# A change to a kernel

A Trainium2 kernel in Tile for eight cores. Each change is traced through the code before it is run; then its result is given, and at the end why.

## The inputs

From the reference program:

~~~python
kernel_name = 'mk_decoder_postln_d1_seqx_r8_f606eb'
~~~

The reference program's inputs, by name, type and shape, before any split over the cores:

~~~text
x: bfloat16 [1, 1024, 128]
ctx_1024: bfloat16 [1, 6404, 128]
L0_attn_qkv_w: bfloat16 [128, 384]
L0_attn_qkv_b: bfloat16 [384]
L0_attn_proj_w: bfloat16 [128, 128]
L0_attn_proj_b: bfloat16 [128]
L0_ffn_gate_w: bfloat16 [8, 128]
L0_ffn_w13_weight: bfloat16 [8, 512, 128]
L0_ffn_w2_weight: bfloat16 [8, 128, 256]
~~~

## The kernel

This version passes the check below.

~~~python
from contextlib import ExitStack
import concourse.bass as bass
from concourse import mybir
from concourse.masks import make_identity
F32 = mybir.dt.float32
F32R = mybir.dt.float32r
F16 = mybir.dt.float16
BF16 = mybir.dt.bfloat16
AF = mybir.ActivationFunctionType
ALU = mybir.AluOpType
AX = mybir.AxisListType
ET = mybir.EngineType
PSUM = bass.MemoryType.PSUM
N = 1024
F = 6404
FM = 6400
NCH = 51
E = 8
SCALE = 8.0 ** -0.5
BETA = 0.89
def input_shard_spec():
    return {}
def kernel(tc, ins, outs):
    nc = tc.nc
    x, ctx = ins["x"], ins["ctx_1024"]
    out = outs[0]
    with (
        tc.tile_pool(name="const", bufs=1) as cp,
        tc.tile_pool(name="work", bufs=1) as wp,
        tc.tile_pool(name="pp", bufs=3) as pp,
        tc.tile_pool(name="gp", bufs=5) as gp,
        tc.tile_pool(name="po", bufs=2, space=PSUM) as po,
        tc.tile_pool(name="pm", bufs=2, space=PSUM) as pm,
        tc.manual_schedule(engines={ET.PE, ET.Activation, ET.DVE, ET.Pool}),
        ExitStack() as es,
    ):
        ps_cm = tc.tile_pool(name="ps", bufs=2, space=PSUM)
        ps = ps_cm.__enter__()
        def mtile(shape, dt=F32, name="m"):
            return pm.tile(shape, dt, name=name, tag="m")
        pid = nc.vector.partition_id()
        xT = cp.tile([128, 1, N], BF16, name="xT")
        nc.sync.dma_start_transpose(out=xT[:], in_=x[0])
        wqkv = cp.tile([128, 384], BF16, name="wqkv")
        nc.scalar.dma_start(out=wqkv[:], in_=ins["L0_attn_qkv_w"][:, :])
        bq = cp.tile([1, 384], BF16, name="bq")
        nc.scalar.dma_start(out=bq[:], in_=ins["L0_attn_qkv_b"][:].unsqueeze(0))
        wpj = cp.tile([128, 128], BF16, name="wpj")
        bp = cp.tile([1, 128], BF16, name="bp")
        bvc = cp.tile([128, 1], BF16, name="bvc")
        gw = cp.tile([128, 8], BF16, name="gw")
        ctxT = cp.tile([128, 1, NCH * 128], BF16, name="ctxT")
        ctxb = cp.tile([128, NCH, 128], BF16, name="ctxb")
        w13T = cp.tile([128, 1, E * 512], BF16, name="w13T")
        w2T = cp.tile([128, 2, E * 128], BF16, name="w2T")
        nc.sync.dma_start_transpose(out=ctxT[:, :, 0:FM], in_=ctx[0, 0:FM])
        nc.sync.dma_start(out=wpj[:], in_=ins["L0_attn_proj_w"][:, :])
        nc.sync.dma_start(out=bp[:], in_=ins["L0_attn_proj_b"][:].unsqueeze(0))
        nc.sync.dma_start(out=bvc[:], in_=ins["L0_attn_qkv_b"][256:384].unsqueeze(1))
        for k in range(5):
            nc.sync.dma_start(
                out=ctxb[:, 10 * k:10 * k + 10, :],
                in_=ctx[0, 1280 * k:1280 * (k + 1)].rearrange("(c p) h -> p c h", p=128),
            )
        idf = cp.tile([128, 128], F32, name="idf")
        make_identity(nc, idf[:])
        tiny = cp.tile([1, 2], F32, name="tiny")
        nc.vector.memset(tiny[:], 0.0)
        warm = cp.tile([128, 256], BF16, name="warm")
        nc.vector.memset(warm[:], 0.0)
        v3 = wp.tile([128, 8, 16, 32], BF16, name="v3")
        nc.gpsimd.memset(v3[:, :, :, 16:32], 1.0)
        nc.scalar.activation(tiny[:, 0:1], tiny[:, 1:2], AF.Exp)
        wt = ps.tile([128, 2, 512], F32, name="wt", tag="s")
        for k in range(13):
            nc.tensor.matmul(wt[:, 0, 0:256], lhsT=warm[:, 0:128], rhs=warm[:, 0:256], start=True, stop=True)
        dirs = cp.tile([128, 2, 8], F32, name="dirs")
        dtmp = [dirs[:, 0], cp.tile([128, 8], F32, name="dt0")[:], cp.tile([128, 8], F32, name="dt1")[:], dirs[:, 1]]
        nc.vector.tensor_reduce(out=dirs[:, 0], in_=idf[:].rearrange("p (g d) -> p d g", d=8), axis=AX.X, op=ALU.add)
        g16 = cp.tile([128, 16], F32, name="g16")
        nc.vector.tensor_reduce(out=g16[:], in_=idf[:].rearrange("p (g d) -> p g d", d=8), axis=AX.X, op=ALU.add)
        for b in range(3):
            a = dtmp[b].rearrange("p (x s y) -> p x s y", s=2, y=1 << b)
            r = dtmp[b + 1].rearrange("p (x s y) -> p x s y", s=2, y=1 << b)
            nc.gpsimd.tensor_add(r[:, :, 0], a[:, :, 0], a[:, :, 1])
            nc.gpsimd.tensor_sub(r[:, :, 1], a[:, :, 0], a[:, :, 1])
        nc.gpsimd.tensor_scalar(dirs[:, 1], dirs[:, 1], 8.0 ** -0.5, None, ALU.mult)
        hb = cp.tile([128, 2, 4, 16], F32, name="hb")
        g4 = g16[:].rearrange("p (t l i) -> p t l i", t=2, l=2)
        dflat = dirs[:].rearrange("p s m -> p (s m)")
        for t in range(2):
            nc.gpsimd.tensor_mul(hb[:, t], dflat.unsqueeze(1).to_broadcast([128, 4, 16]),
                                 g4[:, t, 0, :].unsqueeze(2).to_broadcast([128, 4, 16]))
        lmk = cp.tile([128, 1], F32, name="lmk")
        nc.vector.tensor_reduce(out=lmk[:], in_=g4[:, :, 1, :], axis=AX.XY, op=ALU.add)
        m4 = cp.tile([128, 4], F32, name="m4")
        nc.vector.tensor_reduce(out=m4[:], in_=g4.rearrange("p t l i -> p i t l"), axis=AX.XY, op=ALU.add)
        nml = cp.tile([128, 1], F32, name="nml")
        nc.vector.tensor_scalar_mul(nml[:], lmk[:], -1.0)
        m0 = cp.tile([128, 1], F32, name="m0")
        nc.vector.tensor_scalar(m0[:], lmk[:], -1.0, 1.0, ALU.mult, ALU.add)
        g8 = cp.tile([128, 8], F32, name="g8")
        nc.vector.tensor_reduce(out=g8[:], in_=idf[:].rearrange("p (g m) -> p g m", m=16), axis=AX.X, op=ALU.add)
        bc = cp.tile([128, 2, 2, 4, 8], BF16, name="bc")
        nc.vector.memset(bc[:], 0.0)
        nc.vector.tensor_scalar_mul(bc[:, :, 1, :, 0], g8[:].rearrange("p (t i) -> p t i", t=2), -BETA / 128.0)
        m4f = cp.tile([128, 4, 128], BF16, name="m4f")
        nc.vector.tensor_copy(m4f[:], m4[:].unsqueeze(2).to_broadcast([128, 4, 128]))
        ones = cp.tile([1, 128], BF16, name="ones")
        nc.vector.memset(ones[:], 1.0)
        wq0 = cp.tile([128, 4, 2, 32], BF16, name="wq0")
        nc.vector.memset(wq0[:, :, 1, :], 0.0)
        bq0 = cp.tile([1, 4, 2, 32], BF16, name="bq0")
        nc.vector.memset(bq0[:], 0.0)
        ni0 = cp.tile([128, 128], BF16, name="ni0")
        nc.vector.tensor_scalar(ni0[:], idf[:], m0[:], -1.0, ALU.mult, ALU.mult)
        wk2 = cp.tile([128, 4, 2, 32], BF16, name="wk2")
        wq2 = cp.tile([128, 4, 2, 32], BF16, name="wq2")
        bq2 = cp.tile([1, 4, 2, 32], BF16, name="bq2")
        wq_v = wqkv[:, 0:128].rearrange("p (a c) -> p a c", a=4)
        wk_v = wqkv[:, 128:256].rearrange("p (a c) -> p a c", a=4)
        bq_v = bq[:, 0:128].rearrange("p (a c) -> p a c", a=4)
        for l in range(2):
            nc.vector.tensor_copy(wk2[:, :, l, :], wk_v)
            nc.vector.tensor_copy(wq2[:, :, l, :], wq_v)
            nc.scalar.copy(bq2[:, :, l, :], bq_v)
        nc.scalar.copy(bq0[:, :, 0, :], bq_v)
        def fl(t):
            return t[:].rearrange("p (u t) l c -> p u (t l c)", u=2)
        wk2f, wq2f, wq0f, bq2f, bq0f = fl(wk2), fl(wq2), fl(wq0), fl(bq2), fl(bq0)
        xo = cp.tile([128, 128], BF16, name="xo")
        nc.vector.tensor_copy(xo[:], xT[:, 0, :].rearrange("p (t r) -> p t r", r=8)[:, :, bass.ds(pid, 1)].rearrange("p t r -> p (t r)"))
        nc.vector.tensor_copy(wq0[:, :, 0, :], wq_v)
        onef = cp.tile([128, 128], F32, name="onef")
        mhalf = cp.tile([128, 1], F32, name="mhalf")
        idb = cp.tile([128, 128], BF16, name="idb")
        def late_constants():
            nc.gpsimd.memset(ctxb[:, 50, :], 0.0)
            nc.gpsimd.memset(ctxT[:, 0, FM:], 0.0)
            nc.gpsimd.memset(mhalf[:], -0.5)
            nc.gpsimd.memset(onef[:], 1.0)
            nc.gpsimd.tensor_copy(idb[:], idf[:])
            nc.sync.dma_start(out=ctxb[0:4, 50, :], in_=ctx[0, FM:F])
            with nc.allow_non_contiguous_dma(reason="four columns"):
                nc.sync.dma_start(out=ctxT[:, 0, FM:F], in_=ctx[0, FM:F].rearrange("a b -> b a"))
                nc.sync.dma_start(out=gw[:], in_=ins["L0_ffn_gate_w"][:, :].rearrange("e h -> h e"))
            nc.sync.dma_start_transpose(out=w13T[:], in_=ins["L0_ffn_w13_weight"].rearrange("e i h -> (e i) h"))
            nc.sync.dma_start_transpose(out=w2T[:], in_=ins["L0_ffn_w2_weight"].rearrange("e h i -> (e h) i"))
        kk = wp.tile([128, 2, N], BF16, name="kk")
        kk2 = wp.tile([128, 2, N], BF16, name="kk2")
        qq1 = wp.tile([128, 2, 4, 128], BF16, name="qq1")
        qq2 = wp.tile([128, 2, 4, 128], BF16, name="qq2")
        qh = [wp.tile([128, 128], BF16, name=f"qh{u}") for u in range(2)]
        aq = [wp.tile([128, 128], BF16, name=f"aq{u}") for u in range(2)]
        qz = [wp.tile([128, 128], BF16, name=f"qz{u}") for u in range(2)]
        wc = [wp.tile([128, 128], BF16, name=f"wc{u}") for u in range(2)]
        ma = [wp.tile([128, 1], F32, name=f"ma{u}") for u in range(2)]
        bcf = bc[:].rearrange("p t l i d -> p (t l i d)")
        hbf = hb[:].rearrange("p t i m -> p (t i m)")
        def kproj_mm(u, lo, hi):
            kp = mtile([128, hi - lo], name="kp")
            nc.tensor.matmul(kp[:], lhsT=wk2f[:, u, :], rhs=xT[:, 0, lo:hi], start=True, stop=True)
            return kp
        def khigh(kp, n, eng):
            kh = pp.tile([128, 512], BF16, name="kh")
            if eng is nc.scalar:
                nc.scalar.copy(kh[:, 0:n], kp[:])
            else:
                nc.vector.tensor_copy(kh[:, 0:n], kp[:])
            return kh
        def ksplit(u, lo, hi, kp, kh):
            n = hi - lo
            nc.vector.scalar_tensor_tensor(
                out=kk[:, u, lo:hi], in0=kh[:, 0:n], scalar=nml[:], in1=kp[:], op0=ALU.mult, op1=ALU.add)
            nc.gpsimd.tensor_scalar(kk2[:, u, lo:hi], kh[:, 0:n], m0[:], lmk[:], ALU.mult, ALU.add)
        def kproj(u, lo, hi):
            kp = kproj_mm(u, lo, hi)
            ksplit(u, lo, hi, kp, khigh(kp, hi - lo, nc.vector))
        def kscale(u, kp):
            nc.vector.tensor_reduce(out=ma[u][:], in_=kp[:], axis=AX.X, op=ALU.add, apply_absolute_value=True)
            nc.vector.tensor_scalar(wc[u][:], hbf, ma[u][:], None, ALU.mult)
        def vproj(b):
            vp = mtile([128, 4, 128], name="vp")
            for k in range(4):
                c = 4 * b + k
                nc.tensor.matmul(vp[:, k, :], lhsT=xT[:, 0, 128 * c:128 * (c + 1)], rhs=wqkv[:, 256:384], start=True, stop=True)
            vv = vp[:].rearrange("p c (h d) -> p c h d", d=8)
            sl = slice(4 * b, 4 * b + 4)
            nc.vector.tensor_copy(v3[:, sl, :, 0:8], vv)
            nc.vector.tensor_sub(v3[:, sl, :, 8:16], vv, v3[:, sl, :, 0:8])
        def qproj(u, pool):
            pq = pool.tile([128, 128], F32, name="pq", tag="o" if pool is po else "m")
            nc.tensor.matmul(pq[:], lhsT=wq2f[:, u, :], rhs=xo[:], start=True, stop=False)
            nc.tensor.matmul(pq[:], lhsT=bq2f[:, u, :], rhs=ones[:], start=False, stop=True)
            return pq
        def qsize(u, pool):
            hq = pool.tile([128, 128], F32, name="hq", tag="o" if pool is po else "m")
            nc.tensor.matmul(hq[:], lhsT=wc[u][:], rhs=qh[u][:], start=True, stop=True)
            nc.scalar.activation(aq[u][:], hq[:], AF.Abs)
        def zmat(u, pool):
            z = pool.tile([128, 128], F32, name="z", tag="o" if pool is po else "m")
            nc.tensor.matmul(z[:], lhsT=wq0f[:, u, :], rhs=xo[:], start=True, stop=False)
            nc.tensor.matmul(z[:], lhsT=bq0f[:, u, :], rhs=ones[:], start=False, stop=False)
            nc.tensor.matmul(z[:], lhsT=ni0[:], rhs=qh[u][:], start=False, stop=False)
            nc.tensor.matmul(z[:], lhsT=bcf, rhs=aq[u][:], start=False, stop=True)
            return z
        def expand(dst, src, u):
            nc.vector.tensor_mul(dst[:, u], src[u][:].unsqueeze(1).to_broadcast([128, 4, 128]), m4f[:])
        def S_half(s, u, c, w):
            a, b = ((kk, qq1), (kk2, qq2))[w]
            for t in range(2):
                nc.tensor.matmul(
                    s[:, t, :], lhsT=a[64 * t:64 * t + 64, u, 128 * c:128 * c + 128],
                    rhs=b[64 * t:64 * t + 64, u].rearrange("p i q -> p (i q)"),
                    start=(w == 0), stop=(w == 1))
        def S(u, c):
            s = ps.tile([128, 2, 512], F32, name="s", tag="s")
            S_half(s, u, c, 0)
            S_half(s, u, c, 1)
            return s
        def EXP(s):
            p = pp.tile([128, 2, 512], F16, name="p")
            nc.scalar.activation(p[:], s[:], AF.Exp, scale=SCALE)
            return p
        ops = [None, None]
        def PV(u, c, p):
            if c == 0:
                ops[u] = po.tile([128, 2, 128], F32, name="op", tag="o")
            for t in range(2):
                for i in range(4):
                    nc.tensor.matmul(
                        ops[u][32 * i:32 * i + 32, t, :], lhsT=v3[:, c, 8 * u + 4 * t + i, :],
                        rhs=p[:, t, 128 * i:128 * i + 128],
                        start=(c == 0 and t == 0), stop=(c == 7 and t == 1), skip_group_check=True)
        o = wp.tile([128, 128], F32, name="o")
        def epilogue(u):
            raw = [pp.tile([128, 128], F32, name=f"raw{t}") for t in range(2)]
            tp = mtile([128, 8, 32], name="tp")
            for t in range(2):
                nc.vector.tensor_copy(raw[t][:], ops[u][:, t])
                nc.tensor.transpose(tp[:, 4 * t:4 * t + 4, :], raw[t][:], idf[:])
            if u == 1:
                warm_up(2)
            rd = wp.tile([128, 8], F32, name=f"rd{u}")
            nc.vector.reciprocal(rd[:], tp[:, :, 16])
            t1 = pp.tile([128, 8, 8], F32, name="t1")
            nc.vector.tensor_reduce(out=t1[:], in_=tp[:, :, 0:16].rearrange("p h (s d) -> p h d s", s=2), axis=AX.X, op=ALU.add)
            nc.vector.tensor_mul(o[:, 64 * u:64 * u + 64].rearrange("p (h d) -> p h d", d=8), t1[:],
                                 rd[:].unsqueeze(2).to_broadcast([128, 8, 8]))
        spool = [ps, 1024]
        def warm_up(n):
            wt = spool[0].tile([128, spool[1]], F32, name="wt", tag="s")
            for k in range(n):
                nc.tensor.matmul(wt[:, 0:256], lhsT=warm[:, 0:128], rhs=warm[:, 0:256], start=True, stop=True)
        kp0 = kproj_mm(0, 0, 128)
        pq0 = qproj(0, po)
        kscale(0, kp0)
        kh0 = khigh(kp0, 128, nc.scalar)
        nc.scalar.copy(qh[0][:], pq0[:])
        ksplit(0, 0, 128, kp0, kh0)
        late_constants()
        qsize(0, pm)
        z0 = zmat(0, po)
        expand(qq1, qh, 0)
        nc.scalar.copy(qz[0][:], z0[:])
        kp0 = kproj_mm(0, 128, 512)
        kh0 = khigh(kp0, 384, nc.scalar)
        s_of, p_of = {}, {}
        s_of[0] = ps.tile([128, 2, 512], F32, name="s", tag="s")
        S_half(s_of[0], 0, 0, 0)
        expand(qq2, qz, 0)
        S_half(s_of[0], 0, 0, 1)
        ksplit(0, 128, 512, kp0, kh0)
        vproj(0)
        s_of[1] = S(0, 1)
        def q1():
            pq1 = qproj(1, pm)
            nc.scalar.copy(qh[1][:], pq1[:])
        def k1a():
            kp = kproj_mm(1, 0, 128)
            kh = khigh(kp, 128, nc.vector)
            kscale(1, kp)
            ksplit(1, 0, 128, kp, kh)
        def k1b():
            qsize(1, pm)
        def k1c():
            z1 = zmat(1, pm)
            nc.vector.tensor_copy(qz[1][:], z1[:])
        cs = wp.tile([128, 8], F32, name="cs")
        cjk = wp.tile([128, 1408], BF16, name="cjk")
        def cmax(k):
            nc.vector.tensor_reduce(out=cs[:, k:k + 1], in_=ctxb[:, 10 * k:10 * k + 10, :].rearrange("p c h -> p (c h)"),
                                    axis=AX.X, op=ALU.max, apply_absolute_value=True)
        def csquare():
            nc.scalar.activation(cjk[:], ctxb[:, 40:NCH, :].rearrange("p c h -> p (c h)"), AF.Square, accum_out=cs[:, 4:5])
        def cbound():
            c4 = wp.tile([128, 4], F32, name="c4")
            nc.vector.tensor_mul(c4[:], cs[:, 0:4], cs[:, 0:4])
            nc.vector.tensor_reduce(out=cs[:, 5:6], in_=c4[:], axis=AX.X, op=ALU.max)
            nc.vector.scalar_tensor_tensor(out=cs[:, 6:7], in0=cs[:, 5:6], scalar=128.0, in1=cs[:, 4:5], op0=ALU.mult, op1=ALU.add)
        units = [(u, c) for u in range(2) for c in range(8)]
        side = {
            0: lambda: kproj(0, 512, 1024),
            1: lambda: q1(),
            2: lambda: vproj(1),
            3: lambda: k1a(),
            4: lambda: (k1b(), expand(qq1, qh, 1)),
            5: lambda: (k1c(), kproj(1, 128, 512)),
            6: lambda: (expand(qq2, qz, 1), kproj(1, 512, 1024)),
            8: lambda: cmax(0),
            9: lambda: epilogue(0),
            10: lambda: cmax(1),
            11: lambda: cmax(2),
            12: lambda: cmax(3),
        }
        for n in range(16):
            p_of[n] = EXP(s_of[n])
            if n + 1 >= 2 and n + 1 < 16:
                s_of[n + 1] = S(*units[n + 1])
            if n >= 1:
                PV(*units[n - 1], p_of[n - 1])
            if n in side:
                side[n]()
        bvb = wp.tile([128, 128], BF16, name="bvb")
        nc.gpsimd.tensor_copy(bvb[:], bvc[:].to_broadcast([128, 128]))
        gwf = wp.tile([128, 8], F32, name="gwf")
        nc.gpsimd.tensor_copy(gwf[:], gw[:])
        PV(*units[15], p_of[15])
        csquare()
        warm_up(2)
        epilogue(1)
        y = po.tile([128, 128], F32, name="y", tag="o")
        nc.tensor.matmul(y[:], lhsT=xo[:], rhs=idb[:], start=True, stop=False)
        nc.tensor.matmul(y[:], lhsT=bvb[:], rhs=wpj[:], start=False, stop=False)
        nc.tensor.matmul(y[:], lhsT=ones[:], rhs=bp[:], start=False, stop=False)
        warm_up(3)
        nc.scalar.activation(tiny[:, 0:1], tiny[:, 1:2], AF.Gelu_apprx_tanh)
        oT = mtile([128, 128], name="oT")
        nc.tensor.transpose(oT[:], o[:], idf[:])
        warm_up(3)
        oh = wp.tile([128, 128], BF16, name="oh")
        ol = wp.tile([128, 128], BF16, name="ol")
        cbound()
        nc.scalar.copy(oh[:], oT[:])
        nc.vector.tensor_sub(ol[:], oT[:], oh[:])
        nc.tensor.matmul(y[:], lhsT=oh[:], rhs=wpj[:], start=False, stop=False)
        nc.tensor.matmul(y[:], lhsT=ol[:], rhs=wpj[:], start=False, stop=True)
        ca = mtile([128, 1], name="ca")
        nc.tensor.matmul(ca[:], lhsT=onef[:], rhs=cs[:, 6:7], start=True, stop=True)
        warm_up(11)
        ps_cm.__exit__(None, None, None)
        px = es.enter_context(tc.tile_pool(name="px", bufs=4, space=PSUM))
        spool[:] = [px, 512]
        def layernorm(src, dst, between=None):
            st = pp.tile([128, 6], F32, name="st")
            nc.vector.bn_stats(st[:], src)
            mv = pp.tile([128, 2], F32, name="mv")
            nc.vector.bn_aggr(mv[:], st[:])
            ve = pp.tile([128, 1], F32, name="ve")
            nc.vector.tensor_scalar_add(ve[:], mv[:, 1:2], 1e-5)
            rs = pp.tile([128, 1], F32, name="rs")
            nc.gpsimd.tensor_tensor(rs[:], ve[:], mhalf[:], ALU.pow)
            xc = pp.tile([128, 128], F32, name="xc")
            nc.vector.tensor_scalar_sub(xc[:], src, mv[:, 0:1])
            if between is not None:
                between()
            nc.vector.tensor_scalar_mul(dst, xc[:], rs[:])
        al = wp.tile([128, 1], F32, name="al")
        ia = wp.tile([128, 1], F32, name="ia")
        def hscale():
            ci = wp.tile([128, 1], F32, name="ci")
            nc.vector.tensor_scalar_max(ci[:], ca[:], 1e-30)
            nc.vector.reciprocal(ci[:], ci[:])
            nc.vector.tensor_scalar(al[:], ci[:], 450.0, 1.0, ALU.mult, ALU.min)
            nc.vector.reciprocal(ia[:], al[:])
        x1 = wp.tile([128, 128], F32, name="x1")
        layernorm(y[:], x1[:])
        x1T = mtile([128, 128], name="x1T")
        nc.tensor.transpose(x1T[:], x1[:], idf[:])
        xh = wp.tile([128, 128], BF16, name="xh")
        xl = wp.tile([128, 128], BF16, name="xl")
        warm_up(2)
        nc.scalar.copy(xh[:], x1T[:])
        nc.vector.tensor_sub(xl[:], x1T[:], xh[:])
        hscale()
        acc = po.tile([128, 128], F32, name="acc", tag="o")
        nu = (NCH + 3) // 4
        def S2(k):
            n = min(4, NCH - 4 * k)
            s = px.tile([128, 4, 128], F32, name="s2", tag="s")
            order = ([(w, j) for w in range(2) for j in range(n)] if k == 0
                     else [(w, j) for j in range(n) for w in range(2)])
            for w, j in order:
                c = 4 * k + j
                nc.tensor.matmul(s[:, j, :], lhsT=ctxT[:, 0, 128 * c:128 * c + 128], rhs=(xh, xl)[w][:],
                                 start=(w == 0 and (j == 0 or k > 0)), stop=(w == 1), skip_group_check=(k == 0))
            return s
        def GH(k, s):
            n = min(4, NCH - 4 * k)
            g = gp.tile([128, 4, 128], F32, name="g")
            nc.scalar.activation(g[:, 0:n], s[:, 0:n], AF.Gelu_apprx_tanh)
            h = gp.tile([128, 4, 128], F16, name="h")
            nc.vector.scalar_tensor_tensor(out=h[:, 0:n], in0=s[:, 0:n], scalar=al[:], in1=g[:, 0:n],
                                           op0=ALU.mult, op1=ALU.mult)
            return h
        def AV(k, h):
            n = min(4, NCH - 4 * k)
            for j in range(n):
                c = 4 * k + j
                nc.tensor.matmul(acc[:], lhsT=h[:, j, :], rhs=ctxb[:, c, :], start=(c == 0), stop=(c == NCH - 1))
        hk = {}
        for k in range(nu + 3):
            if k < nu:
                hk[k] = GH(k, S2(k))
            if k >= 3:
                AV(k - 3, hk[k - 3])
        nc.scalar.activation(tiny[:, 0:1], tiny[:, 1:2], AF.Silu)
        y2 = wp.tile([128, 128], F32, name="y2")
        warm_up(14)
        nc.vector.scalar_tensor_tensor(out=y2[:], in0=acc[:], scalar=ia[:], in1=x1[:], op0=ALU.mult, op1=ALU.add)
        x2 = wp.tile([128, 128], F32, name="x2")
        layernorm(y2[:], x2[:])
        ev = wp.tile([128, 8, 128], BF16, name="ev")
        with tc.collective(replica_groups=[list(range(8))], shared_outs=[ev[:]], sems=1) as cc:
            (recv,) = cc.sems
            x2T = mtile([128, 128], name="x2T")
            nc.tensor.transpose(x2T[:], x2[:], idf[:])
            warm_up(2)
            x2b = wp.tile([128, 128], BF16, name="x2b")
            x2f = wp.tile([128, 128], F32, name="x2f")
            nc.scalar.copy(x2b[:], x2T[:])
            nc.vector.tensor_copy(x2f[:], x2T[:])
            gus, sis, acs, oes, tes = {}, {}, {}, {}, {}
            def GU(e):
                gus[e] = px.tile([128, 4, 128], F32, name="gu", tag="s")
                for j in range(4):
                    col = e * 512 + 128 * j
                    nc.tensor.matmul(gus[e][:, j, :], lhsT=w13T[:, 0, col:col + 128], rhs=x2b[:], start=True, stop=True)
            def SILU(e):
                sis[e] = gp.tile([128, 2, 128], F32, name="si")
                nc.scalar.activation(sis[e][:], gus[e][:, 0:2, :], AF.Silu)
            def MUL(e):
                acs[e] = gp.tile([128, 2, 128], BF16, name="ac")
                nc.vector.tensor_mul(acs[e][:], gus[e][:, 2:4, :], sis[e][:])
            def OE(e):
                if e % 2 == 0:
                    oe = po.tile([128, 2, 128], F32, name="oe", tag="o")
                    oes[e], oes[e + 1] = oe[:, 0], oe[:, 1]
                for j in range(2):
                    nc.tensor.matmul(oes[e], lhsT=acs[e][:, j, :], rhs=w2T[:, j, 128 * e:128 * e + 128],
                                     start=(j == 0), stop=(j == 1))
            def SCL(e):
                tes[e] = gp.tile([128, 128], BF16, name="te")
                nc.scalar.activation(tes[e][:], oes[e], AF.Copy, scale=cw[:, e:e + 1])
            def SUM(e):
                nc.tensor.matmul(ym[:], lhsT=idb[:], rhs=tes[e][:], start=(e == 0), stop=(e == 5))
            GU(0)
            lg = mtile([128, 8], name="lg")
            nc.tensor.matmul(lg[:], lhsT=x2f[:], rhs=gwf[:], start=True, stop=True)
            GU(1)
            GU(2)
            GU(3)
            ym = mtile([128, 128], name="ym")
            for e in range(4):
                SILU(e)
            lg3 = lg[:].rearrange("p (g e) -> p g e", e=2)
            lp = wp.tile([128, 4, 2], F32, name="lp")
            nc.vector.tensor_copy(lp[:], lg3)
            gm8 = wp.tile([128, 4, 2], F32, name="gm8")
            nc.vector.tensor_max(gm8[:], lp[:, :, 0:1].to_broadcast([128, 4, 2]), lp[:, :, 1:2].to_broadcast([128, 4, 2]))
            gt = wp.tile([128, 8], F32, name="gt")
            nc.vector.max(gt[:], gm8[:].rearrange("p g e -> p (g e)"))
            mk = wp.tile([128, 8], F32, name="mk")
            nc.vector.tensor_scalar(mk[:], gm8[:].rearrange("p g e -> p (g e)"), gt[:, 2:3], -1e30, ALU.is_lt, ALU.mult)
            lm = wp.tile([128, 8], F32, name="lm")
            nc.vector.tensor_add(lm[:], lp[:].rearrange("p g e -> p (g e)"), mk[:])
            MUL(0)
            t8 = wp.tile([128, 8], F32, name="t8")
            nc.vector.max(t8[:], lm[:])
            MUL(1)
            df = wp.tile([128, 1], F32, name="df")
            nc.vector.tensor_sub(df[:], t8[:, 0:1], t8[:, 1:2])
            th = wp.tile([128, 1], F32, name="th")
            nc.scalar.activation(th[:], df[:], AF.Tanh, scale=0.5)
            MUL(2)
            c2 = wp.tile([128, 8], F32, name="c2")
            nc.vector.tensor_scalar(c2[:], lm[:], t8[:, 1:2], None, ALU.is_ge)
            MUL(3)
            w2s = wp.tile([128, 1], F32, name="w2s")
            nc.vector.tensor_scalar(w2s[:], th[:], -0.5, 0.5, ALU.mult, ALU.add)
            c1 = wp.tile([128, 8], F32, name="c1")
            nc.vector.tensor_scalar(c1[:], lm[:], t8[:, 0:1], th[:], ALU.is_ge, ALU.mult)
            cw = wp.tile([128, 8], F32, name="cw")
            nc.vector.scalar_tensor_tensor(out=cw[:], in0=c2[:], scalar=w2s[:], in1=c1[:], op0=ALU.mult, op1=ALU.add)
            for e in range(4):
                GU(e + 4)
                OE(e)
                SILU(e + 4)
                MUL(e + 4)
            for e in range(4):
                SCL(e)
            SUM(0)
            SUM(1)
            OE(4)
            OE(5)
            SUM(2)
            SUM(3)
            OE(6)
            OE(7)
            for e in range(4, 6):
                SCL(e)
                SUM(e)
            ya = wp.tile([128, 128], F32, name="ya")
            nc.vector.tensor_add(ya[:], ym[:], x2[:])
            yb = wp.tile([128, 128], F32, name="yb")
            nc.vector.scalar_tensor_tensor(out=yb[:], in0=oes[6], scalar=cw[:, 6:7], in1=ya[:], op0=ALU.mult, op1=ALU.add)
            y3 = wp.tile([128, 128], F32, name="y3")
            nc.vector.scalar_tensor_tensor(out=y3[:], in0=oes[7], scalar=cw[:, 7:8], in1=yb[:], op0=ALU.mult, op1=ALU.add)
            x3 = wp.tile([128, 128], BF16, name="x3")
            layernorm(y3[:], x3[:])
            cc.remote_dma_broadcast_einops(ev[:], x3[:], remote_sem=recv, repeat="R p f -> S p R f")
            cc.wait_inc(recv, 16, acquire=[ev[:]])
        nc.sync.dma_start(out=out[0].rearrange("(p r) f -> p r f", r=8), in_=ev[:])
~~~

## The check

Each version is built for the chip and then run in the instruction-level simulator with its race detector on. The run must end, and the outputs must be finite and agree with the reference within bounds. A version can fail by a data race, a semaphore race, a deadlock, NaN or inf, wrong values, a read of memory that it has not written, or a refusal by the build. The simulator fills memory that was never written with NaN and refuses most reads of bytes that still belong to an earlier tile. Tile gives a tile its slot at its first write; tiles of one tag take their slots in the order in which the code first writes them, while other ready work may be reordered; a deadlock over slots is found when the kernel is built.

## Change 1, to the kernel above

~~~diff
--- before.py
+++ after.py
@@ -18,6 +18,8 @@
 E = 8
 SCALE = 8.0 ** -0.5
 BETA = 0.89
+DEN_LO = 1e-3
+DEN_HI = 1e8
 def input_shard_spec():
     return {}
 def kernel(tc, ins, outs):
@@ -233,6 +235,7 @@
                         rhs=p[:, t, 128 * i:128 * i + 128],
                         start=(c == 0 and t == 0), stop=(c == 7 and t == 1), skip_group_check=True)
         o = wp.tile([128, 128], F32, name="o")
+        safe = wp.tile([128, 16], F32, name="safe")
         def epilogue(u):
             raw = [pp.tile([128, 128], F32, name=f"raw{t}") for t in range(2)]
             tp = mtile([128, 8, 32], name="tp")
@@ -243,10 +246,15 @@
                 warm_up(2)
             rd = wp.tile([128, 8], F32, name=f"rd{u}")
             nc.vector.reciprocal(rd[:], tp[:, :, 16])
+            dn = wp.tile([128, 8], F32, name=f"dn{u}")
+            nc.vector.tensor_copy(dn[:], tp[:, :, 16])
             t1 = pp.tile([128, 8, 8], F32, name="t1")
             nc.vector.tensor_reduce(out=t1[:], in_=tp[:, :, 0:16].rearrange("p h (s d) -> p h d s", s=2), axis=AX.X, op=ALU.add)
             nc.vector.tensor_mul(o[:, 64 * u:64 * u + 64].rearrange("p (h d) -> p h d", d=8), t1[:],
                                  rd[:].unsqueeze(2).to_broadcast([128, 8, 8]))
+            dc = wp.tile([128, 8], F32, name=f"dc{u}")
+            nc.vector.tensor_scalar(dc[:], dn[:], DEN_LO, DEN_HI, ALU.max, ALU.min)
+            nc.vector.tensor_tensor(safe[:, 8 * u:8 * u + 8], dc[:], dn[:], ALU.is_equal)
         spool = [ps, 1024]
         def warm_up(n):
             wt = spool[0].tile([128, spool[1]], F32, name="wt", tag="s")
@@ -347,6 +355,8 @@
         nc.tensor.matmul(y[:], lhsT=ol[:], rhs=wpj[:], start=False, stop=True)
         ca = mtile([128, 1], name="ca")
         nc.tensor.matmul(ca[:], lhsT=onef[:], rhs=cs[:, 6:7], start=True, stop=True)
+        nsafe = mtile([1, 16], name="nsafe")
+        nc.tensor.matmul(nsafe[:], lhsT=onef[:, 0:1], rhs=safe[:], start=True, stop=True)
         warm_up(11)
         ps_cm.__exit__(None, None, None)
         px = es.enter_context(tc.tile_pool(name="px", bufs=4, space=PSUM))
@@ -361,9 +371,9 @@
             rs = pp.tile([128, 1], F32, name="rs")
             nc.gpsimd.tensor_tensor(rs[:], ve[:], mhalf[:], ALU.pow)
             xc = pp.tile([128, 128], F32, name="xc")
-            nc.vector.tensor_scalar_sub(xc[:], src, mv[:, 0:1])
             if between is not None:
                 between()
+            nc.vector.tensor_scalar_sub(xc[:], src, mv[:, 0:1])
             nc.vector.tensor_scalar_mul(dst, xc[:], rs[:])
         al = wp.tile([128, 1], F32, name="al")
         ia = wp.tile([128, 1], F32, name="ia")
@@ -374,7 +384,54 @@
             nc.vector.tensor_scalar(al[:], ci[:], 450.0, 1.0, ALU.mult, ALU.min)
             nc.vector.reciprocal(ia[:], al[:])
         x1 = wp.tile([128, 128], F32, name="x1")
-        layernorm(y[:], x1[:])
+        nsum = wp.tile([1, 1], F32, name="nsum")
+        unsafe = wp.tile([1, 1], mybir.dt.int32, name="unsafe")
+        def count():
+            nc.vector.tensor_reduce(out=nsum[:], in_=nsafe[:], axis=AX.X, op=ALU.add)
+            nc.vector.tensor_scalar(unsafe[:], nsum[:], -1.0, 2048.0, ALU.mult, ALU.add)
+        layernorm(y[:], x1[:], count)
+        flag = nc.values_load(unsafe[0:1, 0:1], engines=(ET.PE, ET.Activation, ET.DVE, ET.Pool), min_val=0, max_val=2048,
+                              skip_runtime_bounds_check_because="2048 minus a count of at most 2048 ones")
+        with tc.If(flag != 0, preferred_fallthrough_block=False):
+            for h in range(16):
+                u, t, i = h // 8, h // 4 % 2, h % 4
+                rows = slice(64 * t, 64 * t + 64)
+                sx = [px.tile([128, 512], F32, name="sx", tag="s") for _ in range(2)]
+                for b in range(2):
+                    for w, (ka, qa) in enumerate(((kk, qq1), (kk2, qq2))):
+                        nc.tensor.matmul(sx[b][:], lhsT=qa[rows, u, i, :], rhs=ka[rows, u, 512 * b:512 * b + 512],
+                                         start=(w == 0), stop=(w == 1))
+                mx = pp.tile([128, 4], F32, name="mx")
+                for b in range(2):
+                    nc.vector.tensor_reduce(out=mx[:, b:b + 1], in_=sx[b][:], axis=AX.X, op=ALU.max)
+                nc.vector.tensor_max(mx[:, 2:3], mx[:, 0:1], mx[:, 1:2])
+                nc.vector.tensor_scalar_mul(mx[:, 3:4], mx[:, 2:3], -SCALE)
+                pr = gp.tile([128, 2, 512], F32, name="pr")
+                pt = gp.tile([128, 2, 512], F16, name="pt")
+                for b in range(2):
+                    nc.scalar.activation(pr[:, b, :], sx[b][:], AF.Exp, bias=mx[:, 3:4], scale=SCALE)
+                for b in range(2):
+                    tx = px.tile([128, 512], F32, name="tx", tag="s")
+                    for k in range(4):
+                        nc.tensor.transpose(tx[:, 128 * k:128 * k + 128], pr[:, b, 128 * k:128 * k + 128], idf[:])
+                    nc.vector.tensor_copy(pt[:, b, :], tx[:])
+                ox = mtile([128, 32], name="ox")
+                for c in range(8):
+                    nc.tensor.matmul(ox[:], lhsT=pt[:, c // 4, 128 * (c % 4):128 * (c % 4) + 128], rhs=v3[:, c, h, :],
+                                     start=(c == 0), stop=(c == 7))
+                rx = pp.tile([128, 1], F32, name="rx")
+                nc.vector.reciprocal(rx[:], ox[:, 16:17])
+                os = pp.tile([128, 8], F32, name="os")
+                nc.vector.tensor_reduce(out=os[:], in_=ox[:, 0:16].rearrange("p (s d) -> p d s", s=2), axis=AX.X, op=ALU.add)
+                nc.vector.tensor_scalar_mul(o[:, 8 * h:8 * h + 8], os[:], rx[:])
+            yx = mtile([128, 128], name="yx")
+            oTx = mtile([128, 128], name="oTx")
+            nc.tensor.transpose(oTx[:], o[:], idf[:])
+            nc.scalar.copy(oh[:], oTx[:])
+            nc.vector.tensor_sub(ol[:], oTx[:], oh[:])
+            for k, (a, b) in enumerate(((xo, idb), (bvb, wpj), (ones, bp), (oh, wpj), (ol, wpj))):
+                nc.tensor.matmul(yx[:], lhsT=a[:], rhs=b[:], start=(k == 0), stop=(k == 4))
+            layernorm(yx[:], x1[:])
         x1T = mtile([128, 128], name="x1T")
         nc.tensor.transpose(x1T[:], x1[:], idf[:])
         xh = wp.tile([128, 128], BF16, name="xh")
~~~

### Trace

1. The hunks in order.
 - Constants `DEN_LO`, `DEN_HI`.
 - `safe` [128,16] F32 in `wp`.
 - `epilogue` gains `dn{u}`, `dc{u}` and a write of `safe[:, 8u:8u+8]`, with one more read of `tp`.
 - `nsafe` [1,16] is added to PSUM tag "m" (2 slots), written by an fp32 matmul.
 - In `layernorm`, `xc` moves behind `between()`.
 - `count` writes `nsum` and `unsafe` (int32), and `values_load` puts `unsafe` in four engines' registers.
 - A `tc.If` body is added with tags "s" of `px` (4 banks), "m", new tags `pr`, `pt` in `gp` (5 slots) and `mx`, `rx`, `os` in `pp`. It rewrites `o`, `oh`, `ol`, `x1`.

2. Writers of the new names.
 - `dn` is copied from `tp[:, :, 16]`, which the two transposes fill (`tp[:, 4t:4t+4, :]`, t = 0, 1). `dc` follows from `dn`.
 - `safe` columns 0..7 come from `epilogue(0)` at n = 9 and 8..15 from `epilogue(1)`. Both precede the `nsafe` matmul in code order, so all 16 columns are written when it reads them.
 - The names `dn0`, `dn1`, `dc0`, `dc1` are distinct, so no bufs=1 slot is shared.

3. Operands of the count.
 - The `nsafe` matmul has `lhsT=onef[:, 0:1]` (K=128, M=1) and `rhs=safe[:]` (N=16), both F32. The output is [1,16], 64 bytes in one bank, with start and stop both set.
 - `onef` is set by `nc.gpsimd.memset(onef[:], 1.0)` in `late_constants`.
 - `count` reduces 16 values of at most 128 on partition 0, giving at most 2048. `-1 * nsum + 2048` is an exact integer, so the int32 write holds 0 when every denominator is in range.
 - The sum goes to F32, so no narrow accumulation arises. Vector reads PSUM here, which is permitted, and takes a single PSUM input.

4. Could the moved `xc` read something stale? It reads `src` and `mv[:, 0:1]`, both unchanged by `count`. `dst` still comes after `xc` and `rs`. The move only changes DVE order, and `rs` on Pool depends on `ve`, issued earlier.

5. Tag "m" before the branch.
 - The first writes go `tp` (epilogue 1), `oT`, `ca`, `nsafe`.
 - With slots A and B: `tp` A, `oT` B. `ca` takes A once the `t1` reduction and the `dn` copy are done with `tp`. `nsafe` takes B once `nc.scalar.copy(oh...)` and `tensor_sub(ol...)` have read `oT`.
 - Those two precede the `ol` matmul, which is ahead of `nsafe` on TensorE. No wait points forward.

6. Does the long life of `ca` block the branch? `ca` is last read in `hscale()` by `tensor_scalar_max(ci[:], ca[:], 1e-30)`, after the branch, so A stays taken throughout and only B serves the body.
 - h = 0: `ox` takes B when the `nsafe` reduction in `count` has finished.
 - h = 1: `ox` needs B again. Its previous readers are `reciprocal(rx...)` and the `os` reduction of h = 0, earlier in code. TensorE issues the `sx` matmuls and transposes of h = 1 before that write and none of those waits on it. h = 8 and h = 15 are the same.
 - This needs slots taken from those free, not by strict turns. The slot allocator works from a free pool, so B alone suffices.

7. Then `yx = mtile(...)` and `oTx = mtile(...)` appear together with one slot free. Would that be a cycle?
 - A slot is given at the first write. `oTx` is written first, by the transpose, and is read by the `oh` copy and the `ol` subtraction.
 - The first write of `yx` is the k = 0 matmul, issued after both readers in code. It can take B when they finish, and none of them depends on `yx`.
 - After the branch `x1T` takes B when the inner `layernorm` has read `yx`, or after `nsafe` if the body is skipped. The order of the two calls would matter only if the call reserved the slot.

8. Tag "s" of `px`.
 - `ps_cm.__exit__` frees four banks and `px` takes four. `po` has two and `pm` two, so the total is 8.
 - One trip uses sx0, sx1, tx0, tx1, each 512 F32 = 2 KiB, one bank.
 - At h = 1, sx0 waits for the Exp and max of h = 0, all earlier. The last trip, h = 15, leaves slots that `S2` reuses.

9. Shapes and data in the body.
 - h = 13: u = 1, t = 1, i = 1, rows 64..127. `qa[rows, 1, 1, :]` is 64×128 and `ka[rows, 1, 512b:...]` is 64×512, both BF16 starting at partition 64. The output is [128,512].
 - `v3[:, c, 13, :]` matches `8 * u + 4 * t + i` in `PV`. `o[:, 104:112]` matches 64u + 8·(4t+i) in the epilogue.
 - `pr` is F32, transposed with F32 `idf` into F32 `tx`, then cast to F16 `pt`. F16 against BF16 `v3` is two 16-bit operands.
 - `mx` columns 0..3 are each written before use.
 - The five products of `yx` repeat `y`: `xo·idb`, `bvb·wpj`, `ones·bp`, `oh·wpj`, `ol·wpj`.

10. Do the loop names overwrite something a closure reads later? `h`, `u`, `t`, `i`, `b`, `k`, `a`, `os` are kernel locals now. `GH`, `AV`, `S2` bind their own `h`, `k`, `s`, and the `side` lambdas have already run. `o` and `x1` keep their tiles.

11. SBUF growth: `pr` 4096 B and `pt` 2048 B, five slots each, is 30 KiB. The large items come to about 49 KiB for `const`, 33 for `wp`, 15 for `pp` and 24 for the old `gp`; with 30 added the sum is near 151 KiB. The Trainium skill's SBUF page gives about 208 KiB usable per partition, so this is far from the limit.

12. The branch itself.
 - `flag` is loaded on PE, Activation, DVE and Pool. The body uses PE, Activation, DVE and, through `layernorm`, Pool (`pow`). There is no SP instruction inside, so every body engine has the value.
 - Whether the builder wants a branch on SP as well is not visible in the printed lines.
 - `unsafe` is written by DVE and read by the load; the framework emits that wait, as for the rewrites of `o`, `oh`, `ol` and `x1` against earlier accesses.
 - Exp inside and Gelu after need table switches. The Trainium skill's ScalarE page says a back-end pass places a load before every activation needing one.

13. Values if skipped: `x1` is as before. If taken, the subtracted row maximum keeps Exp at most 1 and each denominator near 1 or more, so the results stay finite and equal to the same softmax. Either path gives the right answer.

14. Weighing: no certain fault was found. The riskiest access is `ox` and `yx` sharing the one free "m" slot while `ca` lives. It is closed by `nc.tensor.transpose(oTx[:], o[:], idf[:])` coming before the first `yx` matmul, with slots given at first write. What remains is the builder's handling of a branch under `manual_schedule`, with a slot deadlock next. The forecast is a pass.

Verdict before the run: it passes the check (chance of passing: 77 in 100).

### Result

The version deadlocked.

~~~text
concourse.bass_interp.DeadlockException: Deadlock detected!
Tile ox_723 (needed by I-695, BassTileConditionalBlock from kernel.py::395) is waiting for a slot of tag 'm' of pool 'pm' (bufs=2); only 1 of that tag's slots is held (by ca_651), but this control-flow block can't start until as many are free as its body uses.
If the tiles on a line above must be live at the same time, raise bufs= for their tag or give some of them another tag.
Core 0, ins I-1374, InstMatmult from kernel.py::436 deadlocked waiting for instruction I-1372, InstTensorScalarPtr from kernel.py::377 to complete in instruction I-1374
Core 0, ins I-1374, InstMatmult from kernel.py::436 deadlocked waiting for instruction I-695, BassTileConditionalBlock from kernel.py::395 to start in instruction I-1374
Core 0, ins I-1374, InstMatmult from kernel.py::436 deadlocked waiting for instruction I-1357, InstMatmult from kernel.py::433 to start in instruction I-1374
Core 0, ins I-1378, InstMatmult from kernel.py::262 deadlocked waiting for instruction I-1333, InstMatmult from kernel.py::416 to start in instruction I-1378
Core 0, ins I-1378, InstMatmult from kernel.py::262 deadlocked waiting for instruction I-1374, InstMatmult from kernel.py::436 to start in instruction I-1378
Core 0, ins I-1379, InstMatmult from kernel.py::262 deadlocked waiting for instruction I-1378, InstMatmult from kernel.py::262 to start in instruction I-1379
Core 0, ins I-1379, InstMatmult from kernel.py::262 deadlocked waiting for instruction I-1333, InstMatmult from kernel.py::416 to start in instruction I-1379
Core 0, ins I-1380, InstTensorCopy from kernel.py::440 deadlocked waiting for instruction I-1374, InstMatmult from kernel.py::436 to complete in instruction I-1380
Core 0, ins I-1380, InstTensorCopy from kernel.py::440 deadlocked waiting for instruction I-695, BassTileConditionalBlock from kernel.py::395 to start in instruction I-1380
Core 0, ins I-1380, InstTensorCopy from kernel.py::440 deadlocked waiting for instru
~~~

## Trying a fix

The message says the block of `tc.If` needs slots of tag 'm' for `ox_723`, while `ca_651` holds one of the two, and that a block cannot start until as many are free as its body uses. The body writes `ox`, `oTx` and `yx` under that tag, so it likely counts both slots. `ca` is last read by `tensor_scalar_max(ci[:], ca[:], 1e-30)` in `hscale()`, called after the branch. That read must follow the block, and the block waits for `ca` to be released: a cycle. Step 6 judged single writes and missed the wait of the whole block. Change 1 set it off by placing the branch between the `ca` matmul and `hscale()`. A repair can end the life of `ca` before the branch; moving the call does so without more PSUM, whose eight banks are taken. The printed message is cut.

~~~diff
--- before.py
+++ after.py
@@ -391,4 +391,5 @@
             nc.vector.tensor_scalar(unsafe[:], nsum[:], -1.0, 2048.0, ALU.mult, ALU.add)
         layernorm(y[:], x1[:], count)
+        hscale()
         flag = nc.values_load(unsafe[0:1, 0:1], engines=(ET.PE, ET.Activation, ET.DVE, ET.Pool), min_val=0, max_val=2048,
                               skip_runtime_bounds_check_because="2048 minus a count of at most 2048 ones")
@@ -440,5 +441,4 @@
         nc.scalar.copy(xh[:], x1T[:])
         nc.vector.tensor_sub(xl[:], x1T[:], xh[:])
-        hscale()
         acc = po.tile([128, 128], F32, name="acc", tag="o")
         nu = (NCH + 3) // 4
~~~

`hscale()` now reads `ca` and `count` reads `nsafe` before the block, so both 'm' slots are free at its start; `al` and `ia` keep their values in `wp`. Tag "s" of `px` has four slots and no earlier tile, and the `pp` tiles of the outer `layernorm` are finished. No tile is added. The remaining risk is a fault behind the deadlock, such as the branch's register handling or a slot wait inside the body; a pass is likelier. Chance of passing: 83 in 100.

The patched version passed the check.

The run confirms that ending `ca`'s life before the branch lets the block start. The patch cures the fault; the change stays whole, and no slot or tile is added. It gives up the place of `hscale()` behind the `xl` subtraction: its four DVE instructions now stand ahead of the branch and of the `x1T` path. The result does not say whether the branch was taken, and the patched version was not run on a chip.

## Why change 1 failed

The rule comes from the message: a control-flow block cannot start until as many slots of a tag are free as its body uses. Everything inside a `tc.If` is scheduled as a discrete unit. Before the change no branch stood between the `ca` matmul and `hscale()`, so each new tile of tag "m" needed only one slot at its own first write, and the other could stay with `ca`.

On a chip. The build stops while the instructions are being ordered, so no program exists and nothing reaches a chip.

The trace in hindsight. The forecast was wrong. Step 6 saw that slot A "stays taken throughout", then closed with "B alone suffices". It assumed that tiles in the body obtain slots one at a time as their predecessors finish, as in straight-line code. Step 7 repeated this for `oTx` and `yx`, resting on slots given at first write. Neither step tested whether the `If` claims its slots as a whole before starting.

The printed code held the quantities to compare: `bufs=2` for `pm`, three `mtile` calls inside `tc.If`, and `hscale()` after it. Calls are not slots: the patched version keeps the three calls and passes with two slots free.

Step 8, which counted four "s" tiles in one trip, holds, and the patched version leaves that tag as it was. Step 14 repeated the false step when it called the sharing of the one free "m" slot closed by the order of the `oTx` transpose and the `yx` matmul. It also ranked a slot deadlock only second among the remaining risks.

To carry over. When a change adds a `tc.If`, subtract from each tag's `bufs` the tiles written before it and last read after it that the body does not use. Compare the rest with the slots the whole body uses, not with what one tile at a time would need.
